# A change to a kernel

A Trainium2 kernel in raw Bass. Each change is traced through the code before it is run; then its result is given, and at the end why.

## The reference

~~~python
import numpy as np
import jax
import jax.numpy as jnp
def _softmax(x, axis=-1):
    return jax.nn.softmax(x, axis=axis)
def _gelu(x):
    return jax.nn.gelu(x, approximate=True)
def _silu(x):
    return jax.nn.silu(x)
def _sigmoid(x):
    return jax.nn.sigmoid(x)
def _layernorm(x, axis=-1, eps=1e-05):
    m = jnp.mean(x, axis=axis, keepdims=True)
    v = jnp.var(x, axis=axis, keepdims=True)
    return (x - m) / jnp.sqrt(v + eps)
def _scatter_add(tgt, idx, src, axis=0):
    return tgt.at[idx].add(src)
def _segment_sum(src, seg, n):
    return jax.ops.segment_sum(src, seg, n)
kernel_name = 'mk_adj_resnorm_d1_adj_r2_2981d6'
def setup_inputs(seed: int=0):
    np.random.seed(seed)
    _w = jnp.asarray
    def _rec_inputs():
        import jax
        import jax.numpy as jnp
        _gk = jax.random.key(seed)
        x = -0.000929 + 1 * jax.random.normal(jax.random.fold_in(_gk, 1), (8192, 64), jnp.float32)
        _w = (1.0 + jnp.arange(8192, dtype=jnp.float32)) ** (-0.5)
        _w = _w / _w.mean()
        _pij = jnp.clip(0.00195312 * _w[:, None] * _w[None, :], 0.0, 1.0)
        _a = jax.random.uniform(jax.random.fold_in(_gk, 2), (8192, 8192)) < _pij
        _a = jnp.logical_or(_a, jnp.eye(8192, dtype=bool))
        _af = _a.astype(jnp.float32)
        _af = _af * jax.random.uniform(jax.random.fold_in(_gk, 3), (8192, 8192), jnp.float32, 0.05, 1)
        adj = _af
        return (x, adj)
    x, adj = _rec_inputs()
    def _L0_gnn_setup():
        import jax, jax.numpy as jnp
        import numpy as np
        N = 8192
        F_IN = 64
        F_OUT = 64
        key = jax.random.key(seed)
        k1, k2, k3 = jax.random.split(key, 3)
        inp = jax.random.normal(k1, (N, F_IN), dtype=jnp.float32)
        adj = jax.random.uniform(k2, (N, N), dtype=jnp.float32)
        limit = np.sqrt(6.0 / (F_IN + F_OUT)).astype(np.float32)
        W = jax.random.uniform(k3, (F_IN, F_OUT), dtype=jnp.float32, minval=-limit, maxval=limit)
        b = jnp.zeros((F_OUT,), dtype=jnp.float32)
        return {'input': inp, 'adj': adj, 'W': W, 'b': b}
    _L0_gnn_all = _L0_gnn_setup()
    _L0_gnn_in = {k: v for k, v in _L0_gnn_all.items() if k in ('W', 'b')}
    del _L0_gnn_all
    return {'x': x, 'adj': adj, 'L0_gnn_W': _L0_gnn_in['W'], 'L0_gnn_b': _L0_gnn_in['b']}
def reference(x, adj, L0_gnn_W, L0_gnn_b):
    import jax
    import jax.numpy as jnp
    def _L0_gnn_ref(input, adj, W, b):
        import jax, jax.numpy as jnp
        import numpy as np
        N = 8192
        F_IN = 64
        F_OUT = 64
        h = input @ W
        out = adj @ h + b
        return out
    x = _layernorm(x + _L0_gnn_ref(x, adj, L0_gnn_W, L0_gnn_b), axis=-1)
    return x
_drawn_inputs = setup_inputs
def setup_inputs(seed=0):
    import zlib
    import numpy as np
    out = dict(_drawn_inputs(seed))
    spreads = {'L0_gnn_b': (0.0, 0.1)}
    factors = {}
    for name, (base, spread) in spreads.items():
        noise = np.random.default_rng([zlib.crc32(name.encode()), seed]).standard_normal(out[name].shape)
        drawn = base * np.exp(spread * noise) if base else spread * noise
        out[name] = jnp.asarray(drawn.astype(out[name].dtype))
    for name, factor in factors.items():
        out[name] = (out[name] * factor).astype(out[name].dtype)
    return out
~~~

## The kernel

This version passes the check below.

~~~python
import concourse.bass as bass
from concourse import mybir
from contextlib import ExitStack
def gnn_residual_layernorm(nc: bass.Bass, x: bass.AP, adj: bass.AP, w: bass.AP, bias: bass.AP, out: bass.AP):
    fp32 = mybir.dt.float32
    ALU = mybir.AluOpType
    ACT = mybir.ActivationFunctionType
    P = 128
    SQ = 32
    NQ = P // SQ
    N, F = x.shape
    QUAD = N // NQ
    CHUNKS = QUAD // SQ
    ROWS = 512
    BLOCKS = N // ROWS
    SUB = ROWS // SQ
    TILES = ROWS // P
    WIDTH = 256
    PIECES = QUAD // WIDTH
    CPP = WIDTH // SQ
    CPT = CPP // 2
    RAW = 4
    TRN = 4
    PAIRS = CHUNKS // 2
    GROUP = 4
    GROUPS = PAIRS // GROUP
    EPS = 1e-5
    assert PIECES % RAW == 0 and PIECES % TRN == 0 and CHUNKS * F * 4 == CPP * ROWS * 4
    ctx = ExitStack()
    with ctx:
        def sb(name, shape):
            return ctx.enter_context(nc.sbuf_tensor(name, shape, fp32))
        def pb(name, shape):
            return ctx.enter_context(nc.psum_tensor(name, shape, fp32))
        def sem(name):
            return ctx.enter_context(nc.semaphore(name))
        raw = sb("raw", [P, RAW, SUB, WIDTH])
        trn = sb("trn", [P, TRN, CPP, SUB, SQ])
        h = sb("h", [P, CHUNKS, F])
        x_chunks = trn[:, TRN - 1, :, :, :].rearrange("p c s q -> p (c s q)")
        x_rows = sb("x_rows", [P, BLOCKS, TILES * F])
        x_t = sb("x_t", [P, 2, GROUP * P])
        w2 = sb("w2", [P, F])
        bias_all = sb("bias_all", [P, TILES, F])
        ident = sb("ident", [P, P])
        fold = sb("fold", [P, F])
        sum_t = sb("sum_t", [P, 2, ROWS])
        y = sb("y", [P, TILES, F])
        centred = sb("centred", [P, TILES, F])
        normed = sb("normed", [P, 2, TILES, F])
        stats = sb("stats", [P, TILES, 6])
        moments = sb("moments", [P, TILES, 2])
        var_eps = sb("var_eps", [P, TILES])
        rstd = sb("rstd", [P, TILES])
        minus_half = sb("minus_half", [P, TILES])
        eps = sb("eps", [P, TILES])
        acc = [pb(f"acc{i}", [P, ROWS]) for i in range(2)]
        rows_ps = pb("rows_ps", [P, TILES, F])
        xt_ps = acc
        h_ps = [[pb(f"h_ps{g}{e}", [P, GROUP * F]) for e in range(2)] for g in range(2)]
        x_landed = sem("x_landed")
        w_landed = sem("w_landed")
        bias_landed = sem("bias_landed")
        rows_landed = sem("rows_landed")
        piece_landed = [sem(f"piece_landed{i}") for i in range(RAW)]
        consts_zeroed = sem("consts_zeroed")
        consts_ready = sem("consts_ready")
        bias_added = sem("bias_added")
        x_transposed = sem("x_transposed")
        x_t_ready = sem("x_t_ready")
        h_done = sem("h_done")
        h_ready = sem("h_ready")
        half_ready = sem("half_ready")
        piece_used = sem("piece_used")
        sum_ready = sem("sum_ready")
        rows_ready = sem("rows_ready")
        y_ready = sem("y_ready")
        moments_ready = sem("moments_ready")
        var_eps_ready = sem("var_eps_ready")
        rstd_ready = sem("rstd_ready")
        centred_ready = sem("centred_ready")
        normed_ready = sem("normed_ready")
        stored = [sem(f"stored{i}") for i in range(2)]
        adj_v = adj.rearrange("(b s q) (a k w) -> b a k q s w", s=SUB, q=SQ, a=NQ, k=PIECES)
        x_v = x.rearrange("(a c r) k -> a r c k", a=NQ, r=SQ)
        x_rows_v = x.rearrange("(b p t) k -> p b (t k)", b=BLOCKS, t=TILES)
        out_v = out.rearrange("(b p t) k -> b p t k", b=BLOCKS, t=TILES)
        block = ctx.enter_context(nc.Block())
        def over_blocks(engine, body):
            for parity in range(2):
                body(parity, parity, True)
            with nc.Fori(1, BLOCKS // 2, 1, engines=[engine]) as i:
                for parity in range(2):
                    body(i * 2 + parity, parity, False)
        def load_quadrants(eng, b, k, first, quadrants):
            if not (first and k < RAW):
                eng.wait_ge(half_ready, (b * PIECES + k - RAW + 1) * 2)
            for a in quadrants:
                eng.dma_start(raw[a * SQ:(a + 1) * SQ, k % RAW, :, :], adj_v[b, a, k]).then_inc(
                    piece_landed[k % RAW], 16)
        @block.sync
        def _(sp):
            for a in range(NQ):
                sp.dma_start(x_chunks[a * SQ:(a + 1) * SQ, :].rearrange("p (c k) -> p c k", k=F),
                             x_v[a]).then_inc(x_landed, 16)
            def body(b, parity, peeled):
                first = peeled and parity == 0
                for k in range(PIECES):
                    load_quadrants(sp, b, k, first, (0, 1))
            over_blocks(mybir.EngineType.SP, body)
        @block.scalar
        def _(act):
            def keep_h(g):
                act.wait_ge(h_done, g + 1)
                for e in range(2):
                    last = nc.scalar.copy(
                        h[:, :, :].rearrange("p (g n e) f -> p g e n f", e=2, n=GROUP)[:, g, e],
                        h_ps[g % 2][e][:, :].rearrange("p (n f) -> p n f", f=F))
                last.then_inc(h_ready, 1)
            act.dma_start(w2[0:F, :], w).then_inc(w_landed, 16)
            act.dma_start(w2[F:2 * F, :], w).then_inc(w_landed, 16)
            for k in range(RAW):
                load_quadrants(act, 0, k, True, (2, 3))
            for g in range(GROUPS):
                act.wait_ge(x_transposed, g + 1)
                if g >= 2:
                    act.wait_ge(h_done, g - 1)
                nc.scalar.copy(x_t[:, g % 2, :], xt_ps[g % 2][:, :]).then_inc(x_t_ready, 1)
                if g >= 1:
                    keep_h(g - 1)
            keep_h(GROUPS - 1)
            def body(b, parity, peeled):
                first = peeled and parity == 0
                for k in range(PIECES):
                    if not (first and k < RAW):
                        load_quadrants(act, b, k, first, (2, 3))
                    if k == 6 and not first:
                        evacuate(b - 1, 1 - parity)
            def evacuate(b, parity):
                act.wait_ge(piece_used, (b + 1) * PIECES)
                nc.scalar.copy(sum_t[:, parity, :], acc[parity][:, :]).then_inc(sum_ready, 1)
            over_blocks(mybir.EngineType.Activation, body)
            evacuate(BLOCKS - 1, 1)
        @block.tensor
        def _(pe):
            pe.wait_ge(consts_ready, 1)
            pe.wait_ge(x_landed, 16 * NQ)
            pe.wait_ge(w_landed, 32)
            def h_group(g):
                pe.wait_ge(x_t_ready, g + 1)
                if g >= 2:
                    pe.wait_ge(h_ready, g - 1)
                for n in range(GROUP):
                    for e in range(2):
                        last = nc.tensor.matmul(h_ps[g % 2][e][:, n * F:(n + 1) * F],
                                                x_t[e * F:(e + 1) * F, g % 2, n * P:(n + 1) * P],
                                                w2[e * F:(e + 1) * F, :], start=True, stop=True)
                last.then_inc(h_done, 1)
            for g in range(GROUPS):
                if g >= 2:
                    pe.wait_ge(x_t_ready, g - 1)
                for n in range(GROUP):
                    at = (g * GROUP + n) * 2 * F
                    last = nc.tensor.transpose(xt_ps[g % 2][:, n * P:(n + 1) * P],
                                               x_chunks[:, at:at + 2 * F], ident[:, :])
                last.then_inc(x_transposed, 1)
                if g >= 1:
                    h_group(g - 1)
            h_group(GROUPS - 1)
            def body(b, parity, peeled):
                first = peeled and parity == 0
                for k in range(PIECES):
                    if first:
                        pe.wait_ge(h_ready, GROUPS)
                    if k == 0 and not peeled:
                        pe.wait_ge(sum_ready, b - 1)
                    for half in range(2):
                        pe.wait_ge(half_ready, (b * PIECES + k) * 2 + half + 1)
                        for c in range(CPT):
                            cc = half * CPT + c
                            chunk = k * CPP + cc
                            e = chunk % 2
                            last = nc.tensor.matmul(
                                acc[parity][e * F:(e + 1) * F, :], h[:, chunk, :],
                                trn[:, k % TRN, cc, :, :].rearrange("p s q -> p (s q)"),
                                start=(chunk < 2), stop=(chunk >= CHUNKS - 2))
                    last.then_inc(piece_used, 1)
                    if k == 3 and not first:
                        to_rows(b - 1, 1 - parity, peeled)
            def to_rows(b, parity, zeroth):
                pe.wait_ge(sum_ready, b + 1)
                if not zeroth:
                    pe.wait_ge(y_ready, b)
                for t in range(TILES):
                    last = nc.tensor.matmul(rows_ps[:, t, :],
                                            sum_t[:, parity, :].rearrange("m (p t) -> m t p", t=TILES)[:, t, :],
                                            fold[:, :], start=True, stop=True)
                last.then_inc(rows_ready, 1)
            over_blocks(mybir.EngineType.PE, body)
            to_rows(BLOCKS - 1, 1, False)
        @block.vector
        def _(dve):
            def add_rows(b, zeroth):
                if not zeroth:
                    dve.wait_ge(centred_ready, b)
                dve.wait_ge(rows_ready, b + 1)
                nc.vector.tensor_tensor(y[:, :, :].rearrange("p t f -> p (t f)"),
                                        rows_ps[:, :, :].rearrange("p t f -> p (t f)"),
                                        x_rows[:, b, :], ALU.add).then_inc(y_ready, 1)
            def row_stats(b):
                dve.wait_ge(y_ready, b + 1)
                for t in range(TILES):
                    nc.vector.bn_stats(stats[:, t, :], y[:, t, :])
            def row_moments(b):
                dve.drain()
                for t in range(TILES):
                    last = nc.vector.bn_aggr(moments[:, t, :], stats[:, t, :])
                last.then_inc(moments_ready, 1)
            def body(b, parity, peeled):
                first = peeled and parity == 0
                for k in range(PIECES):
                    if first and k < RAW:
                        dve.wait_ge(piece_landed[k % RAW], 16 * NQ)
                    else:
                        dve.wait_ge(piece_landed[k % RAW], (b * (PIECES // RAW) + k // RAW + 1) * 16 * NQ)
                    if first and k == TRN - 1:
                        dve.wait_ge(x_transposed, GROUPS)
                    if not (first and k < TRN):
                        dve.wait_ge(piece_used, b * PIECES + k - TRN + 1)
                    for half in range(2):
                        c = half * CPT
                        nc.vector.transpose(
                            trn[:, k % TRN, c:c + CPT, :, :],
                            raw[:, k % RAW, :, c * SQ:(c + CPT) * SQ].rearrange("p s (c r) -> p c s r", r=SQ),
                        ).then_inc(half_ready, 1)
                    if not first:
                        if k == 4:
                            if peeled:
                                dve.wait_ge(bias_added, 1)
                            add_rows(b - 1, peeled)
                        elif k == 5:
                            row_stats(b - 1)
                        elif k == 6:
                            row_moments(b - 1)
            over_blocks(mybir.EngineType.DVE, body)
            add_rows(BLOCKS - 1, False)
            row_stats(BLOCKS - 1)
            row_moments(BLOCKS - 1)
        @block.gpsimd
        def _(pool):
            pool.memset(ident[:, :], 0.0).then_inc(consts_zeroed, 1)
            pool.memset(fold[:, :], 0.0).then_inc(consts_zeroed, 1)
            pool.memset(minus_half[:, :], -0.5).then_inc(consts_zeroed, 1)
            pool.memset(eps[:, :], EPS).then_inc(consts_zeroed, 1)
            pool.wait_ge(consts_zeroed, 4)
            pool.affine_select(out=ident[:, :], in_=ident[:, :], compare_op=ALU.not_equal, fill=1.0,
                               base=0, pattern=[[-1, P]], channel_multiplier=1).then_inc(consts_zeroed, 1)
            pool.affine_select(out=fold[:, :], in_=fold[:, :], compare_op=ALU.not_equal, fill=1.0,
                               base=0, pattern=[[-1, F]], channel_multiplier=1).then_inc(consts_zeroed, 1)
            pool.wait_ge(consts_zeroed, 6)
            pool.affine_select(out=fold[:, :], in_=fold[:, :], compare_op=ALU.not_equal, fill=1.0,
                               base=-F, pattern=[[-1, F]], channel_multiplier=1).then_inc(consts_ready, 1)
            pool.dma_start(bias_all[:, :, :], bias.rearrange("(a b f) -> a b f", a=1, b=1).to_broadcast([P, TILES, F])
                           ).then_inc(bias_landed, 16)
            pool.dma_start(x_rows[:, :, :], x_rows_v).then_inc(rows_landed, 16)
            pool.wait_ge(bias_landed, 16)
            pool.wait_ge(rows_landed, 16)
            for b in range(BLOCKS):
                last = pool.tensor_tensor(x_rows[:, b, :], x_rows[:, b, :],
                                          bias_all[:, :, :].rearrange("p t f -> p (t f)"), ALU.add)
            last.then_inc(bias_added, 1)
            def normalise(b, parity, first):
                pool.wait_ge(moments_ready, b + 1)
                pool.tensor_tensor(var_eps[:, :], moments[:, :, 1], eps[:, :],
                                   ALU.add).then_inc(var_eps_ready, 1)
                pool.wait_ge(var_eps_ready, b + 1)
                pool.tensor_tensor(rstd[:, :], var_eps[:, :], minus_half[:, :],
                                   ALU.pow).then_inc(rstd_ready, 1)
                pool.wait_ge(rstd_ready, b + 1)
                if not first:
                    pool.wait_ge(stored[parity], (b // 2) * 16)
                pool.tensor_tensor(centred[:, :, :], y[:, :, :],
                                   moments[:, :, 0:1].to_broadcast([P, TILES, F]),
                                   ALU.subtract).then_inc(centred_ready, 1)
                pool.wait_ge(centred_ready, b + 1)
                pool.tensor_tensor(normed[:, parity, :, :], centred[:, :, :],
                                   rstd[:, :].rearrange("p (t a) -> p t a", a=1).to_broadcast([P, TILES, F]),
                                   ALU.mult).then_inc(normed_ready, 1)
                pool.wait_ge(normed_ready, b + 1)
                pool.dma_start(out_v[b], normed[:, parity, :, :]).then_inc(stored[parity], 16)
            normalise(0, 0, True)
            normalise(1, 1, True)
            with nc.Fori(1, BLOCKS // 2, 1, engines=[mybir.EngineType.Pool]) as i:
                for parity in range(2):
                    normalise(i * 2 + parity, parity, False)
            for parity in range(2):
                pool.wait_ge(stored[parity], BLOCKS // 2 * 16)
_INS = ['x', 'adj', 'L0_gnn_W', 'L0_gnn_b']
_OUTS = [((8192, 64), 'float32')]
def kernel(**inputs):
    import numpy as _np
    import concourse.bacc as _bacc
    from concourse import mybir as _mybir
    from concourse.bass_utils import run_bass_kernel_spmd as _run
    nc = _bacc.Bacc("TRN2", target_bir_lowering=False, num_devices=1)
    arrays, args = {}, []
    for name in _INS:
        a = _np.ascontiguousarray(inputs[name])
        arrays[f"in_{name}_dram"] = a
        args.append(nc.dram_tensor(f"in_{name}_dram", a.shape, _mybir.dt.from_np(a.dtype), kind="ExternalInput").ap())
    for i, (shape, dtype) in enumerate(_OUTS):
        dt = _mybir.dt.from_np(_np.dtype(dtype))
        args.append(nc.dram_tensor(f"out_{i}_dram", shape, dt, kind="ExternalOutput").ap())
    gnn_residual_layernorm(nc, *args)
    r = _run(nc, [arrays], core_ids=[0])
    return r.results[0]["out_0_dram"]
~~~

## The check

Each version is built for the chip and then run in the instruction-level simulator with its race detector on. The run must end, and the outputs must be finite and agree with the reference within bounds. A version can fail by a data race, a semaphore race, a deadlock, NaN or inf, wrong values, a read of memory that it has not written, or a refusal by the build. The simulator fills memory that was never written with NaN and refuses most reads of bytes that still belong to an earlier tile.

## Change 1, to the kernel above

~~~diff
--- before.py
+++ after.py
@@ -5,6 +5,7 @@
     fp32 = mybir.dt.float32
     ALU = mybir.AluOpType
     ACT = mybir.ActivationFunctionType
+    ENG = mybir.EngineType
     P = 128
     SQ = 32
     NQ = P // SQ
@@ -15,17 +16,23 @@
     BLOCKS = N // ROWS
     SUB = ROWS // SQ
     TILES = ROWS // P
-    WIDTH = 256
+    WIDTH = 512
     PIECES = QUAD // WIDTH
     CPP = WIDTH // SQ
-    CPT = CPP // 2
+    HC = CPP // 2
+    UNITS = 2 * PIECES
+    US = SUB // 2
     RAW = 4
-    TRN = 4
-    PAIRS = CHUNKS // 2
+    TRN = 2
+    PARTS = 4
+    PC = CPP // PARTS
+    XP = N // P
+    XB = ROWS // XP
+    BPQ = BLOCKS // NQ
     GROUP = 4
-    GROUPS = PAIRS // GROUP
+    GROUPS = SQ // GROUP
     EPS = 1e-5
-    assert PIECES % RAW == 0 and PIECES % TRN == 0 and CHUNKS * F * 4 == CPP * ROWS * 4
+    assert UNITS % RAW == 0 and PIECES % TRN == 0 and XP == 2 * SQ and CHUNKS == XP
     ctx = ExitStack()
     with ctx:
         def sb(name, shape):
@@ -34,14 +41,14 @@
             return ctx.enter_context(nc.psum_tensor(name, shape, fp32))
         def sem(name):
             return ctx.enter_context(nc.semaphore(name))
-        raw = sb("raw", [P, RAW, SUB, WIDTH])
+        raw = sb("raw", [P, RAW, US * WIDTH])
         trn = sb("trn", [P, TRN, CPP, SUB, SQ])
         h = sb("h", [P, CHUNKS, F])
-        x_chunks = trn[:, TRN - 1, :, :, :].rearrange("p c s q -> p (c s q)")
-        x_rows = sb("x_rows", [P, BLOCKS, TILES * F])
-        x_t = sb("x_t", [P, 2, GROUP * P])
+        x_sb = trn[:, TRN - 1, HC:CPP, :, :].rearrange("p c s q -> p (c s q)").rearrange(
+            "p (m k) -> p m k", k=F)
+        x_t = sb("x_t", [P, SQ, NQ, SQ])
         w2 = sb("w2", [P, F])
-        bias_all = sb("bias_all", [P, TILES, F])
+        bias_col = sb("bias_col", [P, 1])
         ident = sb("ident", [P, P])
         fold = sb("fold", [P, F])
         sum_t = sb("sum_t", [P, 2, ROWS])
@@ -52,26 +59,27 @@
         moments = sb("moments", [P, TILES, 2])
         var_eps = sb("var_eps", [P, TILES])
         rstd = sb("rstd", [P, TILES])
+        eps = sb("eps", [P, TILES])
         minus_half = sb("minus_half", [P, TILES])
-        eps = sb("eps", [P, TILES])
         acc = [pb(f"acc{i}", [P, ROWS]) for i in range(2)]
         rows_ps = pb("rows_ps", [P, TILES, F])
         xt_ps = acc
         h_ps = [[pb(f"h_ps{g}{e}", [P, GROUP * F]) for e in range(2)] for g in range(2)]
         x_landed = sem("x_landed")
         w_landed = sem("w_landed")
+        bias_zeroed = sem("bias_zeroed")
         bias_landed = sem("bias_landed")
-        rows_landed = sem("rows_landed")
-        piece_landed = [sem(f"piece_landed{i}") for i in range(RAW)]
+        unit_landed = [sem(f"unit_landed{i}") for i in range(RAW)]
+        part_landed = [sem(f"part_landed{i}") for i in range(PARTS)]
         consts_zeroed = sem("consts_zeroed")
         consts_ready = sem("consts_ready")
-        bias_added = sem("bias_added")
         x_transposed = sem("x_transposed")
         x_t_ready = sem("x_t_ready")
         h_done = sem("h_done")
         h_ready = sem("h_ready")
         half_ready = sem("half_ready")
-        piece_used = sem("piece_used")
+        half_used = sem("half_used")
+        sum_left = sem("sum_left")
         sum_ready = sem("sum_ready")
         rows_ready = sem("rows_ready")
         y_ready = sem("y_ready")
@@ -80,113 +88,126 @@
         rstd_ready = sem("rstd_ready")
         centred_ready = sem("centred_ready")
         normed_ready = sem("normed_ready")
+        last_stored = sem("last_stored")
         stored = [sem(f"stored{i}") for i in range(2)]
-        adj_v = adj.rearrange("(b s q) (a k w) -> b a k q s w", s=SUB, q=SQ, a=NQ, k=PIECES)
-        x_v = x.rearrange("(a c r) k -> a r c k", a=NQ, r=SQ)
-        x_rows_v = x.rearrange("(b p t) k -> p b (t k)", b=BLOCKS, t=TILES)
+        adj_v = adj.rearrange("(b g s q) (a k w) -> b a k g q s w", g=2, s=US, q=SQ, a=NQ, k=PIECES)
+        adj_parts = adj.rearrange("(b s q) (a j w) -> b a j q s w", s=SUB, q=SQ, a=NQ, w=PC * SQ)
         out_v = out.rearrange("(b p t) k -> b p t k", b=BLOCKS, t=TILES)
+        x_t_blocks = x_t[:, :, :, :].rearrange("k (b v) a r -> k b a v r", b=BPQ)
+        LAST = BLOCKS - 1
         block = ctx.enter_context(nc.Block())
         def over_blocks(engine, body):
-            for parity in range(2):
-                body(parity, parity, True)
-            with nc.Fori(1, BLOCKS // 2, 1, engines=[engine]) as i:
+            for b in (0, 1):
+                body(b, b, True)
+            with nc.Fori(1, BLOCKS // 2 - 1, 1, engines=[engine]) as i:
                 for parity in range(2):
                     body(i * 2 + parity, parity, False)
-        def load_quadrants(eng, b, k, first, quadrants):
-            if not (first and k < RAW):
-                eng.wait_ge(half_ready, (b * PIECES + k - RAW + 1) * 2)
+            for b in (LAST - 1, LAST):
+                body(b, b % 2, False)
+        def in_parts(b, k):
+            return isinstance(b, int) and b == LAST and k == PIECES - 1
+        def load_unit(eng, b, u, quadrants):
+            if not (isinstance(b, int) and b == 0 and u < RAW):
+                eng.wait_ge(half_ready, (b * UNITS + u - RAW + 1) * 2)
             for a in quadrants:
-                eng.dma_start(raw[a * SQ:(a + 1) * SQ, k % RAW, :, :], adj_v[b, a, k]).then_inc(
-                    piece_landed[k % RAW], 16)
+                at = slice(a * SQ, (a + 1) * SQ)
+                if not in_parts(b, u // 2):
+                    eng.dma_start(raw[at, u % RAW, :].rearrange("q (s w) -> q s w", w=WIDTH),
+                                  adj_v[b, a, u // 2, u % 2]).then_inc(unit_landed[u % RAW], 16)
+            if in_parts(b, u // 2):
+                for j in (0, 1):
+                    part = (u % 2) * 2 + j
+                    for a in quadrants:
+                        at = slice(a * SQ, (a + 1) * SQ)
+                        eng.dma_start(part_slot(part)[at], adj_parts[b, a, (PIECES - 1) * PARTS + part]
+                                      ).then_inc(part_landed[part], 16)
+        def part_slot(part):
+            u = UNITS - 2 + part // 2
+            half = US * WIDTH // 2
+            return raw[:, u % RAW, (part % 2) * half:(part % 2 + 1) * half].rearrange(
+                "p (s w) -> p s w", s=SUB)
         @block.sync
         def _(sp):
-            for a in range(NQ):
-                sp.dma_start(x_chunks[a * SQ:(a + 1) * SQ, :].rearrange("p (c k) -> p c k", k=F),
-                             x_v[a]).then_inc(x_landed, 16)
+            sp.dma_start(x_sb, x.rearrange("(p m) k -> p m k", m=XP)).then_inc(x_landed, 16)
             def body(b, parity, peeled):
-                first = peeled and parity == 0
-                for k in range(PIECES):
-                    load_quadrants(sp, b, k, first, (0, 1))
-            over_blocks(mybir.EngineType.SP, body)
+                for u in range(UNITS):
+                    load_unit(sp, b, u, (0, 1))
+            over_blocks(ENG.SP, body)
+            sp.wait_ge(normed_ready, BLOCKS)
+            sp.dma_start(out_v[LAST], normed[:, LAST % 2, :, :]).then_inc(last_stored, 16)
+            sp.wait_ge(stored[0], BLOCKS // 2 * 16)
+            sp.wait_ge(stored[1], (BLOCKS // 2 - 1) * 16)
+            sp.wait_ge(last_stored, 16)
         @block.scalar
         def _(act):
-            def keep_h(g):
+            act.dma_start(w2[0:F, :], w).then_inc(w_landed, 16)
+            act.dma_start(w2[F:2 * F, :], w).then_inc(w_landed, 16)
+            act.wait_ge(bias_zeroed, 1)
+            act.dma_start(bias_col[0:F, :], bias.rearrange("(f a) -> f a", a=1)).then_inc(bias_landed, 16)
+            for u in range(RAW):
+                load_unit(act, 0, u, (2, 3))
+            for g in range(GROUPS):
+                act.wait_ge(x_transposed, g + 1)
+                for a in range(NQ):
+                    last = nc.scalar.copy(
+                        x_t[:, :, a, g * GROUP:(g + 1) * GROUP],
+                        xt_ps[g % 2][:, :].rearrange("k (r a v) -> k a v r", r=GROUP, a=NQ)[:, a])
+                last.then_inc(x_t_ready, 1)
+            for g in range(GROUPS):
                 act.wait_ge(h_done, g + 1)
                 for e in range(2):
                     last = nc.scalar.copy(
                         h[:, :, :].rearrange("p (g n e) f -> p g e n f", e=2, n=GROUP)[:, g, e],
                         h_ps[g % 2][e][:, :].rearrange("p (n f) -> p n f", f=F))
                 last.then_inc(h_ready, 1)
-            act.dma_start(w2[0:F, :], w).then_inc(w_landed, 16)
-            act.dma_start(w2[F:2 * F, :], w).then_inc(w_landed, 16)
-            for k in range(RAW):
-                load_quadrants(act, 0, k, True, (2, 3))
-            for g in range(GROUPS):
-                act.wait_ge(x_transposed, g + 1)
-                if g >= 2:
-                    act.wait_ge(h_done, g - 1)
-                nc.scalar.copy(x_t[:, g % 2, :], xt_ps[g % 2][:, :]).then_inc(x_t_ready, 1)
-                if g >= 1:
-                    keep_h(g - 1)
-            keep_h(GROUPS - 1)
+            act.wait_ge(bias_landed, 16)
+            def evacuate(b, parity):
+                act.wait_ge(half_used, (b + 1) * PIECES * 2)
+                nc.scalar.activation(sum_t[:, parity, :], acc[parity][:, :], ACT.Identity,
+                                     bias=bias_col[:, 0:1]).then_inc(sum_left, 1)
             def body(b, parity, peeled):
-                first = peeled and parity == 0
-                for k in range(PIECES):
-                    if not (first and k < RAW):
-                        load_quadrants(act, b, k, first, (2, 3))
-                    if k == 6 and not first:
+                for u in range(UNITS):
+                    if not (peeled and parity == 0 and u < RAW):
+                        load_unit(act, b, u, (2, 3))
+                    if u == 6 and not (peeled and parity == 0):
                         evacuate(b - 1, 1 - parity)
-            def evacuate(b, parity):
-                act.wait_ge(piece_used, (b + 1) * PIECES)
-                nc.scalar.copy(sum_t[:, parity, :], acc[parity][:, :]).then_inc(sum_ready, 1)
-            over_blocks(mybir.EngineType.Activation, body)
-            evacuate(BLOCKS - 1, 1)
+            over_blocks(ENG.Activation, body)
+            evacuate(LAST, LAST % 2)
         @block.tensor
         def _(pe):
             pe.wait_ge(consts_ready, 1)
-            pe.wait_ge(x_landed, 16 * NQ)
+            pe.wait_ge(x_landed, 16)
+            for g in range(GROUPS):
+                if g >= 2:
+                    pe.wait_ge(x_t_ready, g - 1)
+                for n in range(GROUP):
+                    for e in range(2):
+                        last = nc.tensor.matmul(xt_ps[g % 2][e * F:(e + 1) * F, n * P:(n + 1) * P],
+                                                x_sb[:, e * SQ + g * GROUP + n, :], ident[:, :],
+                                                start=True, stop=True)
+                last.then_inc(x_transposed, 1)
             pe.wait_ge(w_landed, 32)
-            def h_group(g):
-                pe.wait_ge(x_t_ready, g + 1)
+            pe.wait_ge(x_t_ready, GROUPS)
+            for g in range(GROUPS):
                 if g >= 2:
                     pe.wait_ge(h_ready, g - 1)
                 for n in range(GROUP):
                     for e in range(2):
-                        last = nc.tensor.matmul(h_ps[g % 2][e][:, n * F:(n + 1) * F],
-                                                x_t[e * F:(e + 1) * F, g % 2, n * P:(n + 1) * P],
-                                                w2[e * F:(e + 1) * F, :], start=True, stop=True)
+                        v = g * GROUP + n
+                        last = nc.tensor.matmul(
+                            h_ps[g % 2][e][:, n * F:(n + 1) * F],
+                            x_t[e * F:(e + 1) * F, v, :, :].rearrange("k a r -> k (a r)"),
+                            w2[e * F:(e + 1) * F, :], start=True, stop=True)
                 last.then_inc(h_done, 1)
-            for g in range(GROUPS):
-                if g >= 2:
-                    pe.wait_ge(x_t_ready, g - 1)
-                for n in range(GROUP):
-                    at = (g * GROUP + n) * 2 * F
-                    last = nc.tensor.transpose(xt_ps[g % 2][:, n * P:(n + 1) * P],
-                                               x_chunks[:, at:at + 2 * F], ident[:, :])
-                last.then_inc(x_transposed, 1)
-                if g >= 1:
-                    h_group(g - 1)
-            h_group(GROUPS - 1)
-            def body(b, parity, peeled):
-                first = peeled and parity == 0
-                for k in range(PIECES):
-                    if first:
-                        pe.wait_ge(h_ready, GROUPS)
-                    if k == 0 and not peeled:
-                        pe.wait_ge(sum_ready, b - 1)
-                    for half in range(2):
-                        pe.wait_ge(half_ready, (b * PIECES + k) * 2 + half + 1)
-                        for c in range(CPT):
-                            cc = half * CPT + c
-                            chunk = k * CPP + cc
-                            e = chunk % 2
-                            last = nc.tensor.matmul(
-                                acc[parity][e * F:(e + 1) * F, :], h[:, chunk, :],
-                                trn[:, k % TRN, cc, :, :].rearrange("p s q -> p (s q)"),
-                                start=(chunk < 2), stop=(chunk >= CHUNKS - 2))
-                    last.then_inc(piece_used, 1)
-                    if k == 3 and not first:
-                        to_rows(b - 1, 1 - parity, peeled)
+            pe.wait_ge(h_ready, GROUPS)
+            def multiply(b, parity, k, chunks):
+                for c in chunks:
+                    chunk = k * CPP + c
+                    e = chunk % 2
+                    last = nc.tensor.matmul(acc[parity][e * F:(e + 1) * F, :], h[:, chunk, :],
+                                            trn[:, k % TRN, c, :, :].rearrange("p s q -> p (s q)"),
+                                            start=(chunk < 2), stop=(chunk >= CHUNKS - 2))
+                return last
             def to_rows(b, parity, zeroth):
                 pe.wait_ge(sum_ready, b + 1)
                 if not zeroth:
@@ -196,21 +217,50 @@
                                             sum_t[:, parity, :].rearrange("m (p t) -> m t p", t=TILES)[:, t, :],
                                             fold[:, :], start=True, stop=True)
                 last.then_inc(rows_ready, 1)
-            over_blocks(mybir.EngineType.PE, body)
-            to_rows(BLOCKS - 1, 1, False)
+            def body(b, parity, peeled):
+                first = peeled and parity == 0
+                if not peeled:
+                    pe.wait_ge(sum_left, b - 1)
+                for k in range(PIECES):
+                    if in_parts(b, k):
+                        for part in range(PARTS):
+                            pe.wait_ge(half_ready, (b * UNITS + 2 * k) * 2 + part + 1)
+                            last = multiply(b, parity, k, range(part * PC, (part + 1) * PC))
+                            if part % 2:
+                                last.then_inc(half_used, 1)
+                        continue
+                    for half in range(2):
+                        pe.wait_ge(half_ready, (b * UNITS + 2 * k + 1) * 2 + half + 1)
+                        multiply(b, parity, k, range(half * HC, (half + 1) * HC)).then_inc(half_used, 1)
+                    if k == 1 and not first:
+                        to_rows(b - 1, 1 - parity, peeled)
+            over_blocks(ENG.PE, body)
+            to_rows(LAST, LAST % 2, False)
+        def centre(eng, b):
+            eng.tensor_tensor(centred[:, :, :], y[:, :, :], moments[:, :, 0:1].to_broadcast([P, TILES, F]),
+                              ALU.subtract).then_inc(centred_ready, 1)
+        def scale(eng, b, parity):
+            eng.wait_ge(centred_ready, b + 1)
+            eng.wait_ge(rstd_ready, b + 1)
+            eng.tensor_tensor(normed[:, parity, :, :], centred[:, :, :],
+                              rstd[:, :].rearrange("p (t a) -> p t a", a=1).to_broadcast([P, TILES, F]),
+                              ALU.mult).then_inc(normed_ready, 1)
         @block.vector
         def _(dve):
-            def add_rows(b, zeroth):
+            def add_x(b, parity):
+                dve.wait_ge(sum_left, b + 1)
+                for e in range(2):
+                    at = slice(e * F, (e + 1) * F)
+                    part = sum_t[at, parity, :].rearrange("k (v e r) -> k e v r", e=2, r=SQ)[:, e]
+                    last = nc.vector.tensor_tensor(part, part, x_t_blocks[at, b % BPQ, b // BPQ], ALU.add)
+                last.then_inc(sum_ready, 1)
+            def row_stats(b, zeroth):
                 if not zeroth:
                     dve.wait_ge(centred_ready, b)
                 dve.wait_ge(rows_ready, b + 1)
-                nc.vector.tensor_tensor(y[:, :, :].rearrange("p t f -> p (t f)"),
-                                        rows_ps[:, :, :].rearrange("p t f -> p (t f)"),
-                                        x_rows[:, b, :], ALU.add).then_inc(y_ready, 1)
-            def row_stats(b):
-                dve.wait_ge(y_ready, b + 1)
                 for t in range(TILES):
-                    nc.vector.bn_stats(stats[:, t, :], y[:, t, :])
+                    nc.vector.bn_stats(stats[:, t, :], rows_ps[:, t, :])
+                nc.vector.tensor_copy(y[:, :, :], rows_ps[:, :, :]).then_inc(y_ready, 1)
             def row_moments(b):
                 dve.drain()
                 for t in range(TILES):
@@ -218,36 +268,49 @@
                 last.then_inc(moments_ready, 1)
             def body(b, parity, peeled):
                 first = peeled and parity == 0
-                for k in range(PIECES):
-                    if first and k < RAW:
-                        dve.wait_ge(piece_landed[k % RAW], 16 * NQ)
+                for u in range(UNITS):
+                    k, g = u // 2, u % 2
+                    if in_parts(b, k):
+                        for part in (2 * g, 2 * g + 1):
+                            dve.wait_ge(part_landed[part], 16 * NQ)
+                            if part % 2 == 0:
+                                dve.wait_ge(half_used, (b * PIECES + k - TRN) * 2 + g + 1)
+                            nc.vector.transpose(
+                                trn[:, k % TRN, part * PC:(part + 1) * PC, :, :],
+                                part_slot(part).rearrange("p s (c r) -> p c s r", r=SQ),
+                            ).then_inc(half_ready, 1)
                     else:
-                        dve.wait_ge(piece_landed[k % RAW], (b * (PIECES // RAW) + k // RAW + 1) * 16 * NQ)
-                    if first and k == TRN - 1:
-                        dve.wait_ge(x_transposed, GROUPS)
-                    if not (first and k < TRN):
-                        dve.wait_ge(piece_used, b * PIECES + k - TRN + 1)
-                    for half in range(2):
-                        c = half * CPT
-                        nc.vector.transpose(
-                            trn[:, k % TRN, c:c + CPT, :, :],
-                            raw[:, k % RAW, :, c * SQ:(c + CPT) * SQ].rearrange("p s (c r) -> p c s r", r=SQ),
-                        ).then_inc(half_ready, 1)
+                        dve.wait_ge(unit_landed[u % RAW], (b * (UNITS // RAW) + u // RAW + 1) * 16 * NQ)
+                        for half in range(2):
+                            if g == 0:
+                                if not (first and k < TRN):
+                                    dve.wait_ge(half_used, (b * PIECES + k - TRN) * 2 + half + 1)
+                                elif k == TRN - 1 and half == 1:
+                                    dve.wait_ge(x_transposed, GROUPS)
+                            c = half * HC
+                            nc.vector.transpose(
+                                trn[:, k % TRN, c:c + HC, g * US:(g + 1) * US, :],
+                                raw[:, u % RAW, :].rearrange("p (s c r) -> p c s r", s=US, r=SQ)[:, c:c + HC],
+                            ).then_inc(half_ready, 1)
                     if not first:
-                        if k == 4:
-                            if peeled:
-                                dve.wait_ge(bias_added, 1)
-                            add_rows(b - 1, peeled)
-                        elif k == 5:
-                            row_stats(b - 1)
-                        elif k == 6:
+                        if u == 3:
+                            add_x(b - 1, 1 - parity)
+                        elif u == 5:
+                            row_stats(b - 1, peeled)
+                        elif u == 6:
                             row_moments(b - 1)
-            over_blocks(mybir.EngineType.DVE, body)
-            add_rows(BLOCKS - 1, False)
-            row_stats(BLOCKS - 1)
-            row_moments(BLOCKS - 1)
+            over_blocks(ENG.DVE, body)
+            add_x(LAST, LAST % 2)
+            row_stats(LAST, False)
+            row_moments(LAST)
+            dve.wait_ge(normed_ready, LAST)
+            dve.wait_ge(moments_ready, BLOCKS)
+            centre(dve, LAST)
+            dve.wait_ge(stored[LAST % 2], (LAST // 2) * 16)
+            scale(dve, LAST, LAST % 2)
         @block.gpsimd
         def _(pool):
+            pool.memset(bias_col[:, :], 0.0).then_inc(bias_zeroed, 1)
             pool.memset(ident[:, :], 0.0).then_inc(consts_zeroed, 1)
             pool.memset(fold[:, :], 0.0).then_inc(consts_zeroed, 1)
             pool.memset(minus_half[:, :], -0.5).then_inc(consts_zeroed, 1)
@@ -260,41 +323,26 @@
             pool.wait_ge(consts_zeroed, 6)
             pool.affine_select(out=fold[:, :], in_=fold[:, :], compare_op=ALU.not_equal, fill=1.0,
                                base=-F, pattern=[[-1, F]], channel_multiplier=1).then_inc(consts_ready, 1)
-            pool.dma_start(bias_all[:, :, :], bias.rearrange("(a b f) -> a b f", a=1, b=1).to_broadcast([P, TILES, F])
-                           ).then_inc(bias_landed, 16)
-            pool.dma_start(x_rows[:, :, :], x_rows_v).then_inc(rows_landed, 16)
-            pool.wait_ge(bias_landed, 16)
-            pool.wait_ge(rows_landed, 16)
-            for b in range(BLOCKS):
-                last = pool.tensor_tensor(x_rows[:, b, :], x_rows[:, b, :],
-                                          bias_all[:, :, :].rearrange("p t f -> p (t f)"), ALU.add)
-            last.then_inc(bias_added, 1)
+            def deviation(b):
+                pool.wait_ge(moments_ready, b + 1)
+                pool.tensor_tensor(var_eps[:, :], moments[:, :, 1], eps[:, :], ALU.add).then_inc(var_eps_ready, 1)
+                pool.wait_ge(var_eps_ready, b + 1)
+                pool.tensor_tensor(rstd[:, :], var_eps[:, :], minus_half[:, :], ALU.pow).then_inc(rstd_ready, 1)
             def normalise(b, parity, first):
-                pool.wait_ge(moments_ready, b + 1)
-                pool.tensor_tensor(var_eps[:, :], moments[:, :, 1], eps[:, :],
-                                   ALU.add).then_inc(var_eps_ready, 1)
-                pool.wait_ge(var_eps_ready, b + 1)
-                pool.tensor_tensor(rstd[:, :], var_eps[:, :], minus_half[:, :],
-                                   ALU.pow).then_inc(rstd_ready, 1)
-                pool.wait_ge(rstd_ready, b + 1)
+                deviation(b)
+                centre(pool, b)
                 if not first:
                     pool.wait_ge(stored[parity], (b // 2) * 16)
-                pool.tensor_tensor(centred[:, :, :], y[:, :, :],
-                                   moments[:, :, 0:1].to_broadcast([P, TILES, F]),
-                                   ALU.subtract).then_inc(centred_ready, 1)
-                pool.wait_ge(centred_ready, b + 1)
-                pool.tensor_tensor(normed[:, parity, :, :], centred[:, :, :],
-                                   rstd[:, :].rearrange("p (t a) -> p t a", a=1).to_broadcast([P, TILES, F]),
-                                   ALU.mult).then_inc(normed_ready, 1)
+                scale(pool, b, parity)
                 pool.wait_ge(normed_ready, b + 1)
                 pool.dma_start(out_v[b], normed[:, parity, :, :]).then_inc(stored[parity], 16)
-            normalise(0, 0, True)
-            normalise(1, 1, True)
-            with nc.Fori(1, BLOCKS // 2, 1, engines=[mybir.EngineType.Pool]) as i:
+            for b in (0, 1):
+                normalise(b, b, True)
+            with nc.Fori(1, BLOCKS // 2 - 1, 1, engines=[ENG.Pool]) as i:
                 for parity in range(2):
                     normalise(i * 2 + parity, parity, False)
-            for parity in range(2):
-                pool.wait_ge(stored[parity], BLOCKS // 2 * 16)
+            normalise(LAST - 1, (LAST - 1) % 2, False)
+            deviation(LAST)
 _INS = ['x', 'adj', 'L0_gnn_W', 'L0_gnn_b']
 _OUTS = [((8192, 64), 'float32')]
 def kernel(**inputs):
~~~

### Trace

1. Hunks in order.
- Constants: `WIDTH = 512`, so PIECES = 4, CPP = 16, HC = 8, UNITS = 8, US = 8, RAW = 4, TRN = 2, PARTS = 4, PC = 4, XP = 64, BPQ = 4, GROUPS = 8.
- Buffers: `raw` reshaped, `x_sb` aliases `trn[:, 1, 8:16]`, `x_t` holds all of x transposed, `bias_col` replaces `bias_all`, `x_rows` goes.
- Semaphores: `unit_landed`, `part_landed`, `half_used`, `sum_left`, `bias_zeroed`, `last_stored` are new.
- Views and helpers: `adj_v`, `adj_parts`, `x_t_blocks`, `load_unit`, `part_slot`; the last two blocks are peeled.
- SP: one x load, the final store and the final waits. ACT: bias load, x_t copies, evacuation with bias.
- PE: transposition by matmul against `ident`, then h, halves and parts.
- DVE: `add_x`, statistics from `rows_ps`, the last block's `centre` and `scale`. Pool: `deviation` and `normalise` split.

2. Space. `raw` is 4·4096·4 = 64 KiB, `trn` 2·16·16·32·4 = 64 KiB, `h` 16 KiB, `x_t` 32·4·32·4 = 16 KiB, `sum_t` 4 KiB, the rest about 5 KiB. That is about 169 KiB of 208. PSUM holds 2 + 1 + 4 banks of 8.

3. x alias. Does the main loop overwrite `x_sb` early? It lies in slot 1, chunks 8 to 15: 8·16·32 = 4096 = 64·64 elements. DVE first writes there at u = 2 (k = 1, g = 0), half 1, after `dve.wait_ge(x_transposed, GROUPS)`. Half 0 covers chunks 0 to 7 only, and u = 3 follows on the same queue. The PE waited on `x_landed` first, so the load is ordered too.

4. x indices. `xt_ps[e*F..., n*P...]` gets x[p·64 + e·32 + g·4 + n, k]. With p = a·32 + v this is node a·2048 + (2v+e)·32 + r, r = 4g + n. ACT views columns as `(r a v)` and writes `x_t[:, v, a, r]`, shape [128, 32, 4] on both sides. The h matmul for v takes `(a r)` as 128 columns, giving chunk 2v + e, and `"p (g n e) f"` stores it so. The main loop's partition a·32 + r of chunk c is adj column a·2048 + c·32 + r: a match. The two e values differ in PE row tile for h, and the Trainium skill on PSUM warns against two row tiles in one bank; `h_ps[g%2][0]` and `[1]` are separate banks. For xt they are column tiles in separate quadrants.

5. Reuse of xt and h banks. Group g ≥ 2 waits `x_t_ready` ≥ g − 1, that is, group g − 2 copied. The h groups do the same with `h_ready`. `pe.wait_ge(h_ready, GROUPS)` precedes the main loop's use of `acc`. ACT copies all x_t groups, then all h groups; the PE order is the same, so there is no cycle.

6. Loads. Unit u waits `half_ready` ≥ (8b+u−3)·2, which says unit u − 4 is transposed. For b = 0, u = 4 that is 2; for b = 15, u = 7 it is 248, after unit 123. `unit_landed[u%4]` expects (2b + u//4 + 1)·64, from four quadrant DMAs of one unit. The next unit in that slot is issued only after DVE has waited the full count, so two rounds never share a partial count.

7. Adjacency layout. Row is b·512 + g·256 + s·32 + q, and the transposed output goes to `g*US:(g+1)*US`, so s runs 0 to 15 over both units. Input `(s c r)` has c = 16; slice c:c+8 and output are both [128, 8, 8, 32]. Blocks of 32×32 stay whole, since r and q are the innermost runs.

8. PE against DVE. For piece k, half h the wait is (8b+2k+1)·2+h+1: unit 2k+1's half h, after both halves of unit 2k. At b = 0, k = 0, that is 3 and 4. DVE overwrites slot k%2 after `half_used` ≥ (4b+k−2)·2+half+1, the same half two pieces earlier; b = 1, k = 0 gives 5, piece 2 half 0. The g = 1 writes follow that wait.

9. Parts, b = 15, k = 3. Parts 0, 1 use the two 2048-element halves of slot 2, parts 2, 3 those of slot 3; unit 6 or 7's wait frees them. Each is 16·128 elements; `adj_parts` j = 12 + part starts at column 1536 + 128·part, as k = 3 does. Landed count is 4·16 = 64. PE waits (126)·2+part+1, and `half_ready` gains one per part, two per unit. `half_used` rises on parts 1 and 3, ending at 128, the value `evacuate(15)` awaits.

10. Does `add_x` deadlock? DVE at block b, u = 3 waits `sum_left` ≥ b. ACT evacuates b − 1 after issuing unit 6, which needs only unit 2 of block b transposed; DVE has done units 0 to 3 by then. The evacuation needs `half_used` 8b, which the PE reaches before block b. The PE then stops at `to_rows(b-1)` after k = 1, on `sum_ready`, which `add_x` gives. DVE u = 4 needs piece 0 used, already issued; u = 5 needs `rows_ready`. No cycle. At the end the tail calls repeat this after the last unit.

11. `acc` and `sum_t` reuse. Block b waits `sum_left` ≥ b − 1, block b − 2 evacuated. `sum_t[parity]` is rewritten after block b's matmuls, behind `to_rows(b-2)` in block b − 1 on the PE, where matmuls complete in order.

12. `add_x` values. Row v·64 + e·32 + r of block b is node (b//4)·2048 + (b%4·8+v)·64 + e·32 + r, hence `x_t_blocks[at, b % BPQ, b // BPQ]`, [64, 8, 32]. b = 5 gives a = 1, v from 8: node 2560 = 5·512. Each column gets x on only one half; `fold` sums the halves. Bias sits on partitions 0 to 63, zero elsewhere, so it counts once; ACT waited `bias_zeroed` and `bias_landed`. Both DVE inputs start in one quadrant. The dynamic `%` is register arithmetic like the existing `b // 2`; how the builder lowers it is not printed.

13. Tail statistics. `rows_ps` is read by `bn_stats` then `tensor_copy`, whose `y_ready` frees the bank; VectorE is strict FIFO. `y` and `moments` are rewritten only after `centred_ready` ≥ b. The drain stands between `bn_stats` and `bn_aggr`. Pool's `centre` no longer waits for `rstd`, but `scale` waits for both, and `normed_ready` guards the next `deviation`.

14. Shared semaphores in the last block. `centred_ready` and `normed_ready` get 15 Pool increments and one from DVE. DVE's come after `normed_ready` ≥ 15, which follows every Pool increment, so no wait can be met by the wrong one. `stored[1]` ≥ 112 is blocks 1 to 13, seven stores. DVE waits `moments_ready` 16 before reading its own `moments` and `y`, and `rstd_ready` 16 from Pool. SP stores after 16, and ends on 128, 112 and 16. Loop trips i = 1 to 6 cover blocks 2 to 13.

15. Weighing. No fault is met on the printed lines. The riskiest access is DVE's overwrite of `x_sb` in `trn` slot 1, closed by `dve.wait_ge(x_transposed, GROUPS)`; the split increments are closed by `dve.wait_ge(normed_ready, LAST)`. What remains is the lowering of `b % BPQ`. A pass is forecast.

Verdict before the run: it passes the check (chance of passing: 88 in 100).

### Result

The version passed the check.

## Why change 1 passed

A near version failed with a data race:

~~~text
RaceCondition: Single-core race (core 0)
READ(y) without proper synchronization with prior op WRITE(y) which is DVE instruction #31, but this READ is only synchronized with DVE instructions through #26.
Prior Instruction I-1606 : DVE TensorCopy wait:S[rows_ready]>=1 out=[dt.float32@y_set:[[256, 128], [1, 256]]] in=[dt.float32@rows_ps_set:[[256, 128], [1, 256]]]  update:S[y_ready]++1
Current Instruction I-1607 : DVE BNStats out=[dt.float32@stats_set:[[24, 128], [1, 6]]] in=[dt.float32@y_set:[[256, 128], [1, 64]]] 
~~~

From that version to this one:

~~~diff
--- before.py
+++ after.py
@@ -89,4 +89,5 @@
         centred_ready = sem("centred_ready")
         normed_ready = sem("normed_ready")
+        last_stored = sem("last_stored")
         stored = [sem(f"stored{i}") for i in range(2)]
         adj_v = adj.rearrange("(b g s q) (a k w) -> b a k g q s w", g=2, s=US, q=SQ, a=NQ, k=PIECES)
@@ -134,7 +135,8 @@
             over_blocks(ENG.SP, body)
             sp.wait_ge(normed_ready, BLOCKS)
-            sp.dma_start(out_v[LAST], normed[:, LAST % 2, :, :]).then_inc(stored[LAST % 2], 16)
-            for parity in range(2):
-                sp.wait_ge(stored[parity], BLOCKS // 2 * 16)
+            sp.dma_start(out_v[LAST], normed[:, LAST % 2, :, :]).then_inc(last_stored, 16)
+            sp.wait_ge(stored[0], BLOCKS // 2 * 16)
+            sp.wait_ge(stored[1], (BLOCKS // 2 - 1) * 16)
+            sp.wait_ge(last_stored, 16)
         @block.scalar
         def _(act):
@@ -257,7 +259,7 @@
                     dve.wait_ge(centred_ready, b)
                 dve.wait_ge(rows_ready, b + 1)
+                for t in range(TILES):
+                    nc.vector.bn_stats(stats[:, t, :], rows_ps[:, t, :])
                 nc.vector.tensor_copy(y[:, :, :], rows_ps[:, :, :]).then_inc(y_ready, 1)
-                for t in range(TILES):
-                    nc.vector.bn_stats(stats[:, t, :], y[:, t, :])
             def row_moments(b):
                 dve.drain()
@@ -302,4 +304,5 @@
             row_stats(LAST, False)
             row_moments(LAST)
+            dve.wait_ge(normed_ready, LAST)
             dve.wait_ge(moments_ready, BLOCKS)
             centre(dve, LAST)
~~~

The easiest place to break is `row_stats`. The kernel before the change wrote `y` in `add_rows` and put `dve.wait_ge(y_ready, b + 1)` before `bn_stats` read it. Change 1 drops that wait.

The near version issued `nc.vector.tensor_copy(y[:, :, :], rows_ps[:, :, :])` and then `nc.vector.bn_stats(stats[:, t, :], y[:, t, :])` with nothing between. Its message names that pair: I-1606 TensorCopy writes `y_set` and updates `y_ready`, and I-1607 BNStats reads `y_set`. I-1606's `rows_ready>=1` marks block 0's statistics.

The rule comes from the message and from the Trainium skill's VectorE page: order on one DVE queue does not by itself make a read after write safe, and the pair needs synchronization such as a wait, or the `dve.drain()` that this kernel puts before `bn_aggr`. The page reports stale reads in such pairs on trn2.

Here `bn_stats(stats[:, t, :], rows_ps[:, t, :])` comes first, after `dve.wait_ge(rows_ready, b + 1)`, so it does not depend on the copy. The copy then writes `y`, which Pool, or DVE itself for the last block, reads behind `moments_ready`. `dve.drain()` still separates `bn_stats` from `bn_aggr`. A chip run was not run.

The trace in hindsight. The forecast was right. Step 13 decided it for the near version's place: it followed `rows_ps` through `bn_stats` then `tensor_copy`, and the drain before `bn_aggr`. It did not say that the removed `y_ready` wait is unneeded only because `bn_stats` no longer reads `y`; step 15 ranked `x_sb` as the riskiest access instead. The doubt left in step 12, the lowering of `b % BPQ`, is settled for the build and the simulator. Steps 2 and 4 took each `h_ps` tensor as its own bank; the allocator's placement is not printed, so that rested on a guess. The counts recomputed (248, 128, 112, node 2560) agree with the code.

To carry over. When a change merges DVE steps and drops a wait between them, check whether the later instruction still reads what the earlier one on that engine writes; it then needs a wait or a drain, unless it reads the original source instead.
